# A change to a kernel

A Trainium2 kernel in Tile. Each change is traced through the code before it is run; then its result is given, and at the end why.

## The kernel

This version passes the check below. Parts that the changes do not touch are left out, as marked.

~~~python
from contextlib import ExitStack
import concourse.bass as bass
import concourse.tile as tile
from concourse import mybir
from concourse.masks import make_identity
from concourse._compat import with_exitstack
F32 = mybir.dt.float32
F16 = mybir.dt.float16
F32R = mybir.dt.float32r
BF16 = mybir.dt.bfloat16
I32 = mybir.dt.int32
AF = mybir.ActivationFunctionType
OP = mybir.AluOpType
AX = mybir.AxisListType
SLOPE = 0.2
EPS = 1e-5
ROUND = 1.5 * 2 ** 23
TINY = 1.1754943508222875e-38
def weave(main, n, side, m):
    done = 0
    for i, _ in enumerate(main):
        while done < m * (i + 1) // n:
            next(side, None)
            done += 1
    for _ in side:
        pass
def rows_of(ap, parts, n, offset=0):
    return bass.AP(tensor=ap.tensor, offset=ap.offset + offset, ap=[[0, parts], [1, n]])
@with_exitstack
def tile_sorted_graph(
    ctx: ExitStack,
    tc: tile.TileContext,
# ... lines 33 to 46 left out
):
    nc = tc.nc
    N, D = x.shape
    E = src.shape[0]
    NE = gate_W.shape[1]
    T = 125
    NT = N // T
    KF = D // 128
# ... lines 55 to 58 left out
    NB = (E + 127) // 128
    NC = (NB + 127) // 128
    ND, BITS = 5, 3
    SC = N // ND
    SB = SC // T
    assert SC == SB * T
    def edge(t, side):
        q = t / NT
        return E * q + side * 5.0 * (E * q * (1 - q)) ** 0.5
    window = [(max(0, int(edge(t, -1) // 128)), min(NB - 1, int((edge(t + 1, 1) - 1) // 128)))
              for t in range(NT)]
    assert (E // 32) << (BITS * (ND - 1)) < 1 << 24 or \
        max(hi - lo + 1 for lo, hi in window) * 128 << (BITS * (ND - 1)) <= 1 << 24
    const = ctx.enter_context(tc.tile_pool(name="const", bufs=1))
    adj = ctx.enter_context(tc.tile_pool(name="adj", bufs=1))
    node = ctx.enter_context(tc.tile_pool(name="node", bufs=NT))
    small = ctx.enter_context(tc.tile_pool(name="small", bufs=4))
    psum = ctx.enter_context(tc.tile_pool(name="psum", bufs=8, space=bass.MemoryType.PSUM))
    def bank(name):
        return psum.tile([128, 512], F32, name=name, tag="bank")
    def node_tile(name, pool, dtype=F32):
        return pool.tile([T, D], dtype, name=name, tag="node")
    def split(v, name, pool, relu=False):
        hi = node_tile(name + "_hi", pool, F32R)
        nc.scalar.activation(hi, v, AF.Relu if relu else AF.Copy)
        lo = node_tile(name + "_lo", pool, F32R)
        if relu:
            nc.vector.scalar_tensor_tensor(lo, v, 0.0, hi.bitcast(F32), op0=OP.max, op1=OP.subtract)
        else:
            nc.vector.tensor_sub(lo, v, hi.bitcast(F32))
        return hi, lo
    def load_w(w, name, pool):
        t = pool.tile([128, KF, D], F32, name=name, tag="w")
        nc.sync.dma_start(t, w.rearrange("(k p) n -> p k n", p=128))
        return t
    ident = const.tile([128, 128], F32, name="ident")
    make_identity(nc, ident)
    ones = const.tile([128, 128], F32, name="ones")
    nc.vector.memset(ones, 1.0)
    eps = const.tile([128, 1], F32, name="eps")
    nc.vector.memset(eps, EPS)
    blT = const.tile([128, 2 * NE * KF], F32, name="blT")
    gw_sb = const.tile([128, KF, NE], F32, name="gw_sb")
    gb = const.tile([T, NE], F32, name="gb")
    inv_col = const.tile([T, NT], F32, name="inv_col")
    deg = const.tile([T, NT], F32, name="deg")
    sums = const.tile([T, ND * len(chunks)], F32, name="sums")
    AT = adj.tile([T, NT, N], F32R, name="AT")
    AT32 = AT.bitcast(F32)
    def norms(tiles):
        n = len(tiles)
        mv = small.tile([T, NT, 2], F32, name="mv")
        for i, xt in enumerate(tiles):
            st = small.tile([T, 6], F32, name="st")
            nc.vector.bn_stats(st, xt)
            nc.vector.bn_aggr(mv[:, i, :], st)
        rs = small.tile([T, NT], F32, name="rs")
        nc.scalar.activation(rs[:, :n], mv[:, :n, 1], AF.Sqrt, bias=eps[:T, :])
        nc.vector.reciprocal(rs[:, :n], rs[:, :n])
        return [(mv[:, i, 0:1], rs[:, i:i + 1]) for i in range(n)]
    def normalize(o, xt, norm):
        nc.vector.tensor_scalar(o, xt, norm[0], norm[1], op0=OP.subtract, op1=OP.mult)
    def transposed(o, hT):
        p = bank("p_t")
        pv = p.rearrange("p (k n) -> p k n", k=KF)
        for k in range(KF):
            nc.tensor.transpose(pv[:, k, :T], o[:, k * 128:(k + 1) * 128], ident[:T, :T])
        nc.scalar.activation(hT, pv[:, :, :T], AF.Relu)
    def as_rows(p, columns):
        for i, s in enumerate(columns):
            nc.tensor.transpose(p[:, i * T:(i + 1) * T], s.to_broadcast([T, 128]), ident[:T, :T])
    att = tc.alloc_tile_pool(name="att", bufs=NT, side="right")
    sdb = att.tile([T, N], F32, name="sdb", bufs=1)
    gat = tc.alloc_tile_pool(name="gat", bufs=3, side="right")
    build = tc.alloc_tile_pool(name="build", bufs=1, side="right")
    hot = tc.alloc_tile_pool(name="hot", bufs=2, side="right")
    prep = tc.alloc_tile_pool(name="prep", bufs=1)
    raws = {}
    for name, ap in (("dst", dst), ("src", src)):
        raw = prep.tile([128, NC, 128], I32, name=f"raw_{name}")
# ... lines 139 to 149 left out
    NI = N + 128 - T
    iota = build.tile([128, NI], F16, name="iota")
    nc.gpsimd.iota(iota, pattern=[[1, NI]], base=0, channel_multiplier=0,
                   allow_small_or_imprecise_dtypes=True)
    SW = SC + 2
    RING = max(hi - lo + 1 for lo, hi in window) + 4
    ring = build.tile([128, RING, SW], BF16, name="ring")
    nc.gpsimd.memset(ring, 1.0)
    xs = []
    for t in range(NT):
        xt = node_tile(f"x{t}", node)
        nc.sync.dma_start(xt, x[t * T:(t + 1) * T, :])
        xs.append(xt)
    HD = D // 2
    W_sb = build.tile([128, KF, 2, HD + 1], F32, name="W_sb")
    for k in range(KF):
        nc.sync.dma_start(W_sb[:, k, :, :HD],
                          W[k * 128:(k + 1) * 128, :].rearrange("p (h n) -> p h n", h=2))
    a_b = prep.tile([128, 2, 2, HD], F32, name="a_b")
    nc.sync.dma_start(a_b.rearrange("p a h n -> p (a h n)"), rows_of(a, 128, 2 * D))
    bw_b = build.tile([128, 2, HD + 1], F32, name="bw_b")
    for h in range(2):
        nc.sync.dma_start(bw_b[:, h, :HD], rows_of(b_w, 128, HD, offset=h * HD))
    ba_b = prep.tile([128, 1], F32, name="ba_b")
    nc.sync.dma_start(ba_b, rows_of(b_a, 128, 1))
    nc.sync.dma_start(gw_sb, gate_W.rearrange("(k p) e -> p k e", p=128))
    nc.sync.dma_start(gb, rows_of(gate_b, T, NE))
    bl_sb = prep.tile([2 * NE * KF, 128], F32, name="bl_sb")
    nc.sync.dma_start(bl_sb, bl.rearrange("e l (m p) -> (e l m) p", p=128))
    idx = {}
    for name in ("dst", "src"):
        f = prep.tile([128, NC, 128], F32, name=f"f_{name}")
# ... lines 182 to 185 left out
        i = build.tile([128, NC * 128], F32, name=f"i_{name}")
        nc.vector.tensor_copy(i, p[:, :NC * 128])
        idx[name] = i
    low = build.tile([128, NC * 128], F32, name="low")
    val = build.tile([128, NC * 128], I32, name="val")
    q = prep.tile([128, NC * 128], F32, name="q")
    shift = 0.5 - 0.5 / SC
    nc.vector.tensor_scalar(q, idx["src"], 1.0 / SC, -shift, op0=OP.mult, op1=OP.add)
    nc.vector.tensor_scalar(q, q, ROUND, -ROUND, op0=OP.add, op1=OP.add)
    nc.vector.scalar_tensor_tensor(low, q, float(-SC), idx["src"], op0=OP.mult, op1=OP.add)
    nc.vector.tensor_scalar(val, q, float(BITS), 127.0, op0=OP.mult, op1=OP.add)
    nc.vector.tensor_scalar(val, val, 23, None, op0=OP.logical_shift_left)
    val = val.bitcast(F32)
    for half in range(2):
        junk = prep.tile([128, 2, HD], F32, name="junk", bufs=2)
        for k in range(KF):
            nc.vector.scalar_tensor_tensor(junk, W_sb[:, k, :, :HD], 1.0, a_b[:, half, :, :],
                                           op0=OP.mult, op1=OP.mult,
                                           accum_out=W_sb[:, k, half, HD:])
        nc.vector.scalar_tensor_tensor(junk, bw_b[:, :, :HD], 1.0, a_b[:, half, :, :],
                                       op0=OP.mult, op1=OP.mult, accum_out=bw_b[:, half, HD:])
    nc.vector.tensor_add(bw_b[:, 1, HD:], bw_b[:, 1, HD:], ba_b)
    p = bank("p_bl")
    nc.tensor.transpose(p[:, :2 * NE * KF], bl_sb, ident[:2 * NE * KF, :2 * NE * KF])
    nc.vector.tensor_copy(blT, p[:, :2 * NE * KF])
    hW = []
    xnorms = []
    def project(t):
        if t % 5 == 0:
            xnorms.extend(norms(xs[t:t + 5]))
        xn = hot.tile([T, D], F32, name="xn")
        normalize(xn, xs[t], xnorms[t])
        hT = hot.tile([128, KF, T], F32, name="hT")
        transposed(xn, hT)
        yield
        h = att.tile([T, 2, HD + 1], F32, name=f"hW{t}", tag="hW")
        for half in range(2):
            p = bank("p_h")
            for k in range(KF):
                nc.tensor.matmul(p[:T, :HD + 1], hT[:, k, :], W_sb[:, k, half, :],
                                 start=(k == 0), stop=(k == KF - 1))
            nc.vector.tensor_add(h[:, half, :], p[:T, :HD + 1], bw_b[:T, half, :])
        hW.append(h)
        yield
    def score_rows(ci):
        (t0, t1), c = chunks[ci], cols[ci]
        p = bank("p_row")
        as_rows(p, [hW[t][:, 0, HD:] for t in range(t0, t1)])
        nc.scalar.copy(sdb[:, c], p[:T, :(t1 - t0) * T])
    made = set()
    def count(ci):
        (t0, t1), c = chunks[ci], cols[ci]
        n = c.stop - c.start
        packT = hot.tile([T, SB, 512], I32, name="packT")
        for t in range(t0, t1):
            lo, hi = window[t]
            nb = hi - lo + 1
            hd = hot.tile([128, RING - 4, 128], BF16, name="hd")
            nc.vector.tensor_tensor(
                hd[:, :nb, :], iota[:, None, t * T:t * T + 128].to_broadcast([128, nb, 128]),
                idx["dst"][:, lo:hi + 1, None].to_broadcast([128, nb, 128]), op=OP.is_equal)
            yield
            p = bank("p_a")
            for j in range(lo, hi + 1):
                hs = ring[:, j % RING, :]
                if j not in made:
                    nc.vector.tensor_scalar(hs[:, :SC], iota[:, :SC], low[:, j:j + 1],
                                            val[:, j:j + 1], op0=OP.is_equal, op1=OP.mult)
                    made.add(j)
                nc.tensor.matmul(p[:, :SW], hd[:, j - lo, :], hs, start=(j == lo), stop=(j == hi))
                if (j - lo) % 4 == 3 and j < hi:
                    yield
            pack = hot.tile([T, SC], F32, name="pack")
            nc.scalar.copy(pack, p[:T, :SC])
            nc.scalar.copy(deg[:, t:t + 1], p[:T, SC:SC + 1])
            yield
            p = bank("p_x")
            for b in range(SB):
                nc.tensor.transpose(p[:T, b * T:(b + 1) * T], pack[:, b * T:(b + 1) * T],
                                    ident[:T, :T])
            nc.scalar.copy(packT[:, :, (t - t0) * T:(t - t0 + 1) * T],
                           p[:T, :SC].rearrange("p (b n) -> p b n", b=SB))
        for d in range(ND):
            dig = hot.tile([T, SB, 512], I32, name="dig")
            if d < ND - 1:
                nc.vector.tensor_scalar(dig[:, :, :n], packT[:, :, :n], BITS * d, (1 << BITS) - 1,
                                        op0=OP.logical_shift_right, op1=OP.bitwise_and)
            else:
                nc.vector.tensor_scalar(dig[:, :, :n], packT[:, :, :n], BITS * d, None,
                                        op0=OP.logical_shift_right)
            k = ci * ND + d
            nc.scalar.activation(AT[:, d * SB:(d + 1) * SB, c], dig[:, :, :n], AF.Copy,
                                 accum_out=sums[:, k:k + 1])
            yield
    def attend(ci):
        (t0, t1), c = chunks[ci], cols[ci]
        n = c.stop - c.start
        po = [bank("p_o") for _ in range(t0, t1)]
        den = gat.tile([T, 512], F32, name="den", bufs=2)
        ls = {}
        for s in range(NT + 1):
            if s < NT:
                z = gat.tile([T, 512], F32, name="z")
                nc.scalar.activation(z[:, :n], sdb[:, c], AF.Identity, bias=hW[s][:, 1, HD:])
                l = ls[s] = gat.tile([T, 512], F32, name="l")
                nc.vector.scalar_tensor_tensor(l[:, :n], z[:, :n], SLOPE, z[:, :n],
                                               op0=OP.mult, op1=OP.max)
                nc.scalar.activation(l[:, :n], l[:, :n], AF.Exp)
                yield
            if s > 0:
                P = gat.tile([T, 512], F32, name="P")
                nc.vector.tensor_mul(P[:, :n], ls.pop(s - 1)[:, :n], AT32[:, s - 1, c])
                if s == 1:
                    nc.gpsimd.tensor_copy(den[:, :n], P[:, :n])
                else:
                    nc.gpsimd.tensor_add(den[:, :n], den[:, :n], P[:, :n])
                for i in range(t1 - t0):
                    nc.tensor.matmul(po[i][:T, :], P[:, i * T:(i + 1) * T], hW[s - 1][:, :, :HD],
                                     start=(s == 1), stop=(s == NT))
                yield
        p = bank("p_den")
        for i in range(t1 - t0):
            nc.tensor.matmul(p[:T, i:i + 1], den[:, i * T:(i + 1) * T], ones[:T, :1],
                             start=True, stop=True)
        rden = small.tile([T, 4], F32, name="rden")
        nc.vector.tensor_scalar(rden[:, :t1 - t0], p[:T, :t1 - t0], TINY, None, op0=OP.max)
# ... lines 312 to 315 left out
        yield
    def second_norm(ci):
        (t0, t1), c = chunks[ci], cols[ci]
        p = bank("p_deg")
# ... lines 320 to 323 left out
        for t, norm in zip(range(t0, t1), found):
# ... lines 325 to 329 left out
            yield
    def gate(t):
        for k in range(KF):
            nc.tensor.matmul(pg[:, t, :], h2T[:, k, t * T:(t + 1) * T], gw_sb[:, k, :],
                             start=(k == 0), stop=(k == KF - 1))
        yield
    def in_turn(*tasks):
        for t in tasks:
            yield from t
    prep.release()
    def steps(ci):
        blocks = [window[t][1] - window[t][0] + 1 for t in range(*chunks[ci])]
        return sum(2 + (nb - 1) // 4 for nb in blocks) + ND
# ... lines 343 to 347 left out
    nc.vector.tensor_scalar(inv_col, deg, 1.0, None, op0=OP.max)
    nc.vector.reciprocal(inv_col, inv_col)
    nc.vector.tensor_reduce(sums[:, :1], sums, axis=AX.X, op=OP.add)
    p = bank("p_sum")
    nc.tensor.matmul(p[:T, :1], ones[:T, :T], sums[:, :1], start=True, stop=True)
    nc.vector.tensor_copy(total, p[:1, :1])
    hot.release()
    build.release()
    feat = ctx.enter_context(tc.tile_pool(name="feat", bufs=1))
    h2T = feat.tile([128, KF, N], F32, name="h2T", tag="feat")
    h2 = [None] * NT
    halves = tc.alloc_tile_pool(name="halves", bufs=2 * NT)
    inv = halves.tile([128, N], F32, name="inv", bufs=1)
# ... lines 361 to 363 left out
    early = range(chunks[2][0])
    weave(second_norm(2), 1 + 2 * (NT - len(early)), in_turn(*(gate(t) for t in early)), len(early))
    for t in range(len(early), NT):
        for _ in gate(t):
            pass
    gat.release()
    att.release()
    g = const.tile([T, NT, NE], F32, name="g")
    nc.vector.tensor_tensor(g, pg, gb[:, None, :].to_broadcast([T, NT, NE]), op=OP.add)
    gm = const.tile([T, NT], F32, name="gm")
    nc.vector.tensor_reduce(gm, g, axis=AX.X, op=OP.max)
    nc.vector.tensor_tensor(g, g, gm[:, :, None].to_broadcast([T, NT, NE]), op=OP.subtract)
    nc.scalar.activation(g, g, AF.Exp)
    nc.vector.tensor_reduce(gm, g, axis=AX.X, op=OP.add)
    nc.vector.reciprocal(gm, gm)
    nc.vector.tensor_tensor(g, g, gm[:, :, None].to_broadcast([T, NT, NE]), op=OP.mult)
    rank = const.tile([T, NE, NT], F32, name="rank")
    for e in range(NE):
        nc.vector.memset(rank[:, e, :], float(NE - 1 - e))
    for e in range(NE):
        for f in range(e + 1, NE):
            ge = small.tile([T, NT], F32, name="ge")
            nc.vector.tensor_tensor(ge, g[:, :, e], g[:, :, f], op=OP.is_ge)
            nc.vector.tensor_sub(rank[:, e, :], rank[:, e, :], ge)
            nc.vector.tensor_add(rank[:, f, :], rank[:, f, :], ge)
    gw = const.tile([T, NE, NT], F32, name="gw")
    for e in range(NE):
        nc.vector.scalar_tensor_tensor(gw[:, e, :], rank[:, e, :], 2.0, g[:, :, e],
                                       op0=OP.is_lt, op1=OP.mult)
    late = ctx.enter_context(tc.tile_pool(name="late", bufs=KF, side="right"))
    wts = ctx.enter_context(tc.tile_pool(name="wts", bufs=3, side="right"))
    agT = [late.tile([128, N], F32, name="agT") for _ in range(KF)]
    thirds = [slice(0, 418), slice(418, 834), slice(834, N)]
    for c in thirds:
        n = c.stop - c.start
        for m in range(KF):
            p = bank("p_ag")
            for s in range(NT):
                for i in range(2):
                    nc.tensor.matmul(p[:, :n], h2[s][i][:, m * 128:(m + 1) * 128], AT[:, s, c],
                                     start=(s == 0 and i == 0), stop=(s == NT - 1 and i == 1))
            nc.vector.tensor_mul(agT[m][:, c], p[:, :n], inv[:, c])
    halves.release()
    halves = ctx.enter_context(tc.tile_pool(name="halves2", bufs=2 * NT))
    late_node = ctx.enter_context(tc.tile_pool(name="late_node", bufs=5))
    for e in range(NE):
        wl0, wr0 = load_w(Wl[e, 0], "wl0", wts), load_w(Wr[e, 0], "wr0", wts)
        h1T = [late.tile([128, N], F32, name="h1T") for _ in range(KF)]
        for c in thirds:
            n = c.stop - c.start
            for m in range(KF):
                ms = slice(m * 128, (m + 1) * 128)
                p = bank("p_1")
                for k in range(KF):
                    nc.tensor.matmul(p[:, :n], wr0[:, k, ms], h2T[:, k, c], start=(k == 0),
                                     stop=False)
                for k in range(KF):
                    nc.tensor.matmul(p[:, :n], wl0[:, k, ms], agT[k][:, c], start=False,
                                     stop=(k == KF - 1))
                col = (2 * e) * KF + m
                nc.scalar.activation(h1T[m][:, c], p[:, :n], AF.Relu, bias=blT[:, col:col + 1])
        wl1, wr1 = load_w(Wl[e, 1], "wl1", wts), load_w(Wr[e, 1], "wr1", wts)
        b1 = node_tile("b1", late_node)
        nc.sync.dma_start(b1, rows_of(bl[e, 1], T, D))
        us = []
        for s in range(NT):
            p = bank("p_u")
            for k in range(KF):
                nc.tensor.matmul(p[:T, :], h1T[k][:, s * T:(s + 1) * T], wl1[:, k, :],
                                 start=(k == 0), stop=(k == KF - 1))
            us.append(split(p[:T, :], "u", halves))
        for t in range(NT):
            ts = slice(t * T, (t + 1) * T)
            p = bank("p_r")
            for k in range(KF):
                nc.tensor.matmul(p[:T, :], h1T[k][:, ts], wr1[:, k, :], start=(k == 0),
                                 stop=(k == KF - 1))
            own = node_tile("own", late_node)
            nc.vector.tensor_add(own, p[:T, :], b1)
            p = bank("p_2")
            for s in range(NT):
                for i in range(2):
                    nc.tensor.matmul(p[:T, :], AT[:, s, ts], us[s][i],
                                     start=(s == 0 and i == 0), stop=(s == NT - 1 and i == 1))
            y = node_tile("y", late_node)
            nc.vector.scalar_tensor_tensor(y, p[:T, :], inv_col[:, t:t + 1], own,
                                           op0=OP.mult, op1=OP.add)
            nc.scalar.activation(y, y, AF.Relu, scale=gw[:, e, t:t + 1])
            nc.gpsimd.tensor_add(xs[t], xs[t], y)
            if e == NE - 1:
                nc.sync.dma_start(out[t * T:(t + 1) * T, :], xs[t])
@with_exitstack
def tile_any_graph(
    ctx: ExitStack,
    tc: tile.TileContext,
    x: bass.AP,
# ... lines 460 to 471 left out
):
    nc = tc.nc
    N, D = x.shape
    E = src.shape[0]
    NE = gate_W.shape[1]
    T = 125
    NT = N // T
    KF = D // 128
# ... lines 480 to 483 left out
    JE = E // 128
    tail = E - JE * 128
    NJ = JE + (tail > 0)
    const = ctx.enter_context(tc.tile_pool(name="const", bufs=1))
    adj = ctx.enter_context(tc.tile_pool(name="adj", bufs=1))
    node = ctx.enter_context(tc.tile_pool(name="node", bufs=3 * NT))
    feat = ctx.enter_context(tc.tile_pool(name="feat", bufs=KF))
    wts = ctx.enter_context(tc.tile_pool(name="wts", bufs=3))
    small = ctx.enter_context(tc.tile_pool(name="small", bufs=4))
    psum = ctx.enter_context(tc.tile_pool(name="psum", bufs=8, space=bass.MemoryType.PSUM))
    def bank(name):
        return psum.tile([128, 512], F32, name=name, tag="bank")
    def node_tile(name):
        return node.tile([T, D], F32, name=name, tag="node")
    def load_w(w, name):
        t = wts.tile([128, KF, D], F32, name=name, tag="w")
        nc.sync.dma_start(t, w.rearrange("(k p) n -> p k n", p=128))
        return t
    ident = const.tile([128, 128], F32, name="ident")
    make_identity(nc, ident)
    ones = const.tile([128, 128], F32, name="ones")
    nc.vector.memset(ones, 1.0)
    blT = const.tile([128, 2 * NE * KF], F32, name="blT")
    gw_sb = const.tile([128, KF, NE], F32, name="gw_sb")
    gb = const.tile([T, NE], F32, name="gb")
    s_dst = const.tile([T, NT], F32, name="s_dst")
    s_src = const.tile([T, NT], F32, name="s_src")
    sdb = const.tile([T, N], F32, name="sdb")
    AT = [adj.tile([T, N], F32, name=f"AT{s}") for s in range(NT)]
    degp = const.tile([T, N], F32, name="degp")
    def layernorm(xt, o):
        st = small.tile([T, 6], F32, name="st")
        nc.vector.bn_stats(st, xt)
        mv = small.tile([T, 2], F32, name="mv")
        nc.vector.bn_aggr(mv, st)
        sd = small.tile([T, 1], F32, name="sd")
        nc.vector.tensor_scalar(sd, mv[:, 1:2], EPS, None, op0=OP.add)
        nc.scalar.activation(sd, sd, AF.Sqrt)
        rs = small.tile([T, 1], F32, name="rs")
        nc.vector.reciprocal(rs, sd)
        nc.vector.tensor_scalar(o, xt, mv[:, 0:1], rs, op0=OP.subtract, op1=OP.mult)
    def transposed(o, t, hT):
        p = bank("p_t")
        pv = p.rearrange("p (k n) -> p k n", k=KF)
        for k in range(KF):
            nc.tensor.transpose(pv[:, k, :T], o[:, k * 128:(k + 1) * 128], ident[:T, :T])
        for k in range(KF):
            nc.scalar.activation(hT[k][:, t * T:(t + 1) * T], pv[:, k, :T], AF.Relu)
    with tc.tile_pool(name="build", bufs=1) as build, tc.tile_pool(name="hot", bufs=4) as hot:
        idx = {}
        for name, ap in (("dst", dst), ("src", src)):
            raw = build.tile([128, JE], I32, name=f"raw_{name}")
            nc.sync.dma_start(raw, ap[:JE * 128].rearrange("(p j) -> p j", p=128))
            f = build.tile([128, NJ], F32, name=f"f_{name}")
            if tail:
                rt = build.tile([tail, 1], I32, name=f"tail_{name}")
# ... lines 540 to 544 left out
        NI = N + 6
        iota = build.tile([128, NI], F16, name="iota")
        nc.gpsimd.iota(iota, pattern=[[1, NI]], base=0, channel_multiplier=0,
                       allow_small_or_imprecise_dtypes=True)
        xs = []
# ... lines 550 to 554 left out
        bw_b = build.tile([T, D], F32, name="bw_b")
        nc.sync.dma_start(bw_b, rows_of(b_w, T, D))
        a_b = build.tile([T, 2 * D], F32, name="a_b")
        nc.sync.dma_start(a_b, rows_of(a, T, 2 * D))
        ba_b = build.tile([T, 1], F32, name="ba_b")
# ... lines 560 to 562 left out
        bl_sb = build.tile([2 * NE * KF, 128], F32, name="bl_sb")
        nc.sync.dma_start(bl_sb, bl.rearrange("e l (m p) -> (e l m) p", p=128))
        hW = []
        def project():
            hT = [feat.tile([128, N], F32, name="hT", tag="feat") for _ in range(KF)]
            p = bank("p_bl")
            nc.tensor.transpose(p[:, :2 * NE * KF], bl_sb, ident[:2 * NE * KF, :2 * NE * KF])
            nc.vector.tensor_copy(blT, p[:, :2 * NE * KF])
            for t in range(NT):
                xn = hot.tile([T, D], F32, name="xn", bufs=2)
                layernorm(xs[t], xn)
                transposed(xn, t, hT)
            for t in range(NT):
                p = bank("p_h")
                for k in range(KF):
                    nc.tensor.matmul(p[:T, :], hT[k][:, t * T:(t + 1) * T], W_sb[:, k, :],
                                     start=(k == 0), stop=(k == KF - 1))
                h = node_tile(f"hW{t}")
                nc.vector.tensor_add(h, p[:T, :], bw_b)
                hW.append(h)
                for s, half in ((s_dst, 0), (s_src, 1)):
                    junk = hot.tile([T, D], F32, name="junk", bufs=2)
                    nc.vector.scalar_tensor_tensor(junk, h, 1.0, a_b[:, half * D:(half + 1) * D],
                                                   op0=OP.mult, op1=OP.mult,
                                                   accum_out=s[:, t:t + 1])
            nc.vector.tensor_scalar(s_src, s_src, ba_b, None, op0=OP.add)
            for (t0, t1), c in zip(chunks, cols):
                p = bank("p_row")
                for t in range(t0, t1):
                    nc.tensor.transpose(p[:T, (t - t0) * T:(t - t0 + 1) * T],
                                        s_dst[:, t:t + 1].to_broadcast([T, T]), ident[:T, :T])
                nc.scalar.copy(sdb[:, c], p[:T, :(t1 - t0) * T])
        SW = 2 * T + 4
        for g in range(NT // 2):
            pa = [[bank("p_a") for _ in cols] for _ in range(2)]
            for j in range(NJ):
                hs = hot.tile([128, SW], F16, name="hs")
                nc.vector.tensor_scalar(hs, iota[:, g * 2 * T:g * 2 * T + SW],
                                        idx["src"][:, j:j + 1], None, op0=OP.is_equal)
                hd = hot.tile([128, N], F16, name="hd")
# ... lines 603 to 618 left out
    h2T = [feat.tile([128, N], F32, name="h2T", tag="feat") for _ in range(KF)]
    h2 = [None] * NT
    with tc.tile_pool(name="gat", bufs=3) as gat:
        for ci, ((t0, t1), c) in enumerate(zip(chunks, cols)):
            n = (t1 - t0) * T
            po = [bank("p_o") for _ in range(t0, t1)]
            den = gat.tile([T, 512], F32, name="den", bufs=2)
            for s in range(NT):
                z = gat.tile([T, 512], F32, name="z")
                nc.scalar.activation(z[:, :n], sdb[:, c], AF.Identity, bias=s_src[:, s:s + 1])
                l = gat.tile([T, 512], F32, name="l")
# ... lines 630 to 632 left out
                P = gat.tile([T, 512], F32, name="P")
# ... lines 634 to 643 left out
            inv = gat.tile([T, 512], F32, name="inv", bufs=1)
# ... lines 645 to 650 left out
            rden = small.tile([T, 4], F32, name="rden")
# ... lines 652 to 671 left out
    g = const.tile([T, NT, NE], F32, name="g")
    nc.vector.tensor_tensor(g, pg, gb[:, None, :].to_broadcast([T, NT, NE]), op=OP.add)
    gm = const.tile([T, NT], F32, name="gm")
    nc.vector.tensor_reduce(gm, g, axis=AX.X, op=OP.max)
    nc.vector.tensor_tensor(g, g, gm[:, :, None].to_broadcast([T, NT, NE]), op=OP.subtract)
    nc.scalar.activation(g, g, AF.Exp)
    nc.vector.tensor_reduce(gm, g, axis=AX.X, op=OP.add)
    nc.vector.reciprocal(gm, gm)
    nc.vector.tensor_tensor(g, g, gm[:, :, None].to_broadcast([T, NT, NE]), op=OP.mult)
    rank = const.tile([T, NE, NT], F32, name="rank")
    for e in range(NE):
        nc.vector.memset(rank[:, e, :], float(NE - 1 - e))
    for e in range(NE):
        for f in range(e + 1, NE):
            ge = small.tile([T, NT], F32, name="ge")
# ... lines 687 to 689 left out
    gw = const.tile([T, NE, NT], F32, name="gw")
# ... lines 691 to 693 left out
    late = ctx.enter_context(tc.tile_pool(name="late", bufs=KF))
    agT = [late.tile([128, N], F32, name="agT") for _ in range(KF)]
# ... lines 696 to 703 left out
    for e in range(NE):
        wl0, wr0 = load_w(Wl[e, 0], "wl0"), load_w(Wr[e, 0], "wr0")
        h1T = [late.tile([128, N], F32, name="h1T") for _ in range(KF)]
# ... lines 707 to 719 left out
        wl1, wr1 = load_w(Wl[e, 1], "wl1"), load_w(Wr[e, 1], "wr1")
        b1 = node_tile("b1")
        nc.sync.dma_start(b1, rows_of(bl[e, 1], T, D))
        us = []
# ... lines 724 to 745 left out
def tile_gat_then_moe_sage(ctx: ExitStack, tc: tile.TileContext, *args):
    nc = tc.nc
    flag = ctx.enter_context(tc.tile_pool(name="flag", bufs=1))
    total = flag.tile([1, 1], I32, name="total")
    tile_sorted_graph(tc, *args, total)
    E = args[1].shape[0]
    counted = nc.values_load(total[:1, :1], min_val=0, max_val=1 << 24,
                             skip_runtime_bounds_check_because="it is compared, and addresses nothing")
    with tc.If(counted != E):
        tile_any_graph(tc, *args)
_INS = ["x", "src", "dst", "L0_gnn_W", "L0_gnn_b_w", "L0_gnn_a", "L0_gnn_b_a", "L1_gnn_gate_W",
        "L1_gnn_gate_b", "L1_gnn_Wl", "L1_gnn_bl", "L1_gnn_Wr"]
_OUT = ((1250, 512), "float32")
def kernel(**inputs):
# ... lines 760 to 766 left out
    for name in _INS:
        v = _np.ascontiguousarray(inputs[name])
        arrays[f"in_{name}_dram"] = v
        args.append(nc.dram_tensor(f"in_{name}_dram", v.shape, _mybir.dt.from_np(v.dtype),
                                   kind="ExternalInput").ap())
    args.append(nc.dram_tensor("out_dram", _OUT[0], _mybir.dt.from_np(_np.dtype(_OUT[1])),
# ... lines 773 to 778 left out
~~~

## The check

Each version is built for the chip and then run in the instruction-level simulator with its race detector on. The run must end, and the outputs must be finite and agree with the reference within bounds. A version can fail by a data race, a semaphore race, a deadlock, NaN or inf, wrong values, a read of memory that it has not written, or a refusal by the build. The simulator fills memory that was never written with NaN and refuses most reads of bytes that still belong to an earlier tile. Tile gives a tile its slot at its first write; tiles of one tag take their slots in the order in which the code first writes them, while other ready work may be reordered; a deadlock over slots is found when the kernel is built. The race detector takes semaphore waits and drains, with what follows from them, as order. Queue order serves between TensorE's matmuls and transposes, except in the row-tile case below; on another engine it does not order a compute instruction's write after an earlier compute instruction's read, whatever the distance. It also counts as data races, when nothing orders them, two engines on one PSUM bank and 32-partition quadrant, reads included; two matmuls from different row tiles of one tiling mode into one bank and quadrant; and two Pool instructions in which different Q7 cores both read or both write the same 16 partitions, the cores being counted from each operand's start partition. A wait on an engine's compute instruction covers its earlier compute instructions. Most reads of SBUF or PSUM bytes last written under another tensor's name are refused, padding included.

## Change 1, to the kernel above

~~~diff
--- before.py
+++ after.py
@@ -9,6 +9,7 @@
 F32R = mybir.dt.float32r
 BF16 = mybir.dt.bfloat16
 I32 = mybir.dt.int32
+U32 = mybir.dt.uint32
 AF = mybir.ActivationFunctionType
 OP = mybir.AluOpType
 AX = mybir.AxisListType
@@ -70,9 +71,11 @@
     assert (E // 32) << (BITS * (ND - 1)) < 1 << 24 or \
         max(hi - lo + 1 for lo, hi in window) * 128 << (BITS * (ND - 1)) <= 1 << 24
     const = ctx.enter_context(tc.tile_pool(name="const", bufs=1))
-    adj = ctx.enter_context(tc.tile_pool(name="adj", bufs=1))
-    node = ctx.enter_context(tc.tile_pool(name="node", bufs=NT))
     small = ctx.enter_context(tc.tile_pool(name="small", bufs=4))
+    dram = ctx.enter_context(tc.tile_pool(name="dram", bufs=1, space=bass.MemoryType.DRAM))
+    feat = ctx.enter_context(tc.tile_pool(name="feat", bufs=1, side="right"))
+    adj = tc.alloc_tile_pool(name="adj", bufs=1)
+    node = tc.alloc_tile_pool(name="node", bufs=NT)
     psum = ctx.enter_context(tc.tile_pool(name="psum", bufs=8, space=bass.MemoryType.PSUM))
     def bank(name):
         return psum.tile([128, 512], F32, name=name, tag="bank")
@@ -91,18 +94,26 @@
         t = pool.tile([128, KF, D], F32, name=name, tag="w")
         nc.sync.dma_start(t, w.rearrange("(k p) n -> p k n", p=128))
         return t
+    SLOTS = 128
+    NS = -(-N // SLOTS)
+    packs = dram.tile([N, SC], F32, name="packs")
+    slots = dram.tile([SLOTS * NE * NS, 4], F32, name="slots")
     ident = const.tile([128, 128], F32, name="ident")
     make_identity(nc, ident)
     ones = const.tile([128, 128], F32, name="ones")
     nc.vector.memset(ones, 1.0)
     eps = const.tile([128, 1], F32, name="eps")
     nc.vector.memset(eps, EPS)
-    blT = const.tile([128, 2 * NE * KF], F32, name="blT")
     gw_sb = const.tile([128, KF, NE], F32, name="gw_sb")
     gb = const.tile([T, NE], F32, name="gb")
     inv_col = const.tile([T, NT], F32, name="inv_col")
     deg = const.tile([T, NT], F32, name="deg")
     sums = const.tile([T, ND * len(chunks)], F32, name="sums")
+    ones_h = const.tile([128, 128], BF16, name="ones_h")
+    nc.vector.memset(ones_h, 1.0)
+    many = const.tile([1, NE], I32, name="many")
+    slot = const.tile([SLOTS, NE * NS, 4], F32, name="slot")
+    reads = const.tile([SLOTS, NE * NS], U32, name="reads")
     AT = adj.tile([T, NT, N], F32R, name="AT")
     AT32 = AT.bitcast(F32)
     def norms(tiles):
@@ -127,8 +138,9 @@
     def as_rows(p, columns):
         for i, s in enumerate(columns):
             nc.tensor.transpose(p[:, i * T:(i + 1) * T], s.to_broadcast([T, 128]), ident[:T, :T])
-    att = tc.alloc_tile_pool(name="att", bufs=NT, side="right")
-    sdb = att.tile([T, N], F32, name="sdb", bufs=1)
+    att = tc.alloc_tile_pool(name="att", bufs=1, side="right")
+    sdb = att.tile([T, N], F32, name="sdb")
+    hW = feat.tile([T, NT, 2, D // 2 + 1], F32, name="hW", tag="second")
     gat = tc.alloc_tile_pool(name="gat", bufs=3, side="right")
     build = tc.alloc_tile_pool(name="build", bufs=1, side="right")
     hot = tc.alloc_tile_pool(name="hot", bufs=2, side="right")
@@ -153,8 +165,21 @@
                    allow_small_or_imprecise_dtypes=True)
     SW = SC + 2
     RING = max(hi - lo + 1 for lo, hi in window) + 4
-    ring = build.tile([128, RING, SW], BF16, name="ring")
+    first = feat.tile([128, KF * N], F32, name="first", tag="first")
+    ring = first[:, :RING * SW // 2].bitcast(BF16).rearrange("p (r n) -> p r n", r=RING)
+    spare = first[:, RING * SW // 2:]
     nc.gpsimd.memset(ring, 1.0)
+    empty = spare[:, 2 * D:2 * D + NE * NS * 4].bitcast(I32).rearrange("p (j w) -> p j w", w=4)
+    nc.gpsimd.memset(empty, 0)
+    nc.gpsimd.memset(empty[:, :, 0], N)
+    rec = const.tile([T, 2, NT, 4], F32, name="rec")
+    nc.gpsimd.memset(rec, 0.0)
+    for r in range(2):
+        nc.gpsimd.iota(rec.bitcast(I32)[:, r, :, 0], pattern=[[T, NT]], base=0, channel_multiplier=1)
+    before = const.tile([T, T], BF16, name="before")
+    nc.gpsimd.memset(before, 1.0)
+    nc.gpsimd.affine_select(before, before, pattern=[[1, T]], compare_op=OP.is_gt, fill=0.0, base=0,
+                            channel_multiplier=-1)
     xs = []
     for t in range(NT):
         xt = node_tile(f"x{t}", node)
@@ -165,7 +190,7 @@
     for k in range(KF):
         nc.sync.dma_start(W_sb[:, k, :, :HD],
                           W[k * 128:(k + 1) * 128, :].rearrange("p (h n) -> p h n", h=2))
-    a_b = prep.tile([128, 2, 2, HD], F32, name="a_b")
+    a_b = spare[:, :2 * D].rearrange("p (a h n) -> p a h n", a=2, h=2)
     nc.sync.dma_start(a_b.rearrange("p a h n -> p (a h n)"), rows_of(a, 128, 2 * D))
     bw_b = build.tile([128, 2, HD + 1], F32, name="bw_b")
     for h in range(2):
@@ -174,8 +199,8 @@
     nc.sync.dma_start(ba_b, rows_of(b_a, 128, 1))
     nc.sync.dma_start(gw_sb, gate_W.rearrange("(k p) e -> p k e", p=128))
     nc.sync.dma_start(gb, rows_of(gate_b, T, NE))
-    bl_sb = prep.tile([2 * NE * KF, 128], F32, name="bl_sb")
-    nc.sync.dma_start(bl_sb, bl.rearrange("e l (m p) -> (e l m) p", p=128))
+    nc.sync.dma_start(slots.rearrange("(p j) w -> p (j w)", p=SLOTS),
+                      empty.rearrange("p j w -> p (j w)").bitcast(F32))
     idx = {}
     for name in ("dst", "src"):
         f = prep.tile([128, NC, 128], F32, name=f"f_{name}")
@@ -197,7 +222,7 @@
     nc.vector.tensor_scalar(val, val, 23, None, op0=OP.logical_shift_left)
     val = val.bitcast(F32)
     for half in range(2):
-        junk = prep.tile([128, 2, HD], F32, name="junk", bufs=2)
+        junk = prep.tile([128, 2, HD], F32, name="junk")
         for k in range(KF):
             nc.vector.scalar_tensor_tensor(junk, W_sb[:, k, :, :HD], 1.0, a_b[:, half, :, :],
                                            op0=OP.mult, op1=OP.mult,
@@ -205,10 +230,6 @@
         nc.vector.scalar_tensor_tensor(junk, bw_b[:, :, :HD], 1.0, a_b[:, half, :, :],
                                        op0=OP.mult, op1=OP.mult, accum_out=bw_b[:, half, HD:])
     nc.vector.tensor_add(bw_b[:, 1, HD:], bw_b[:, 1, HD:], ba_b)
-    p = bank("p_bl")
-    nc.tensor.transpose(p[:, :2 * NE * KF], bl_sb, ident[:2 * NE * KF, :2 * NE * KF])
-    nc.vector.tensor_copy(blT, p[:, :2 * NE * KF])
-    hW = []
     xnorms = []
     def project(t):
         if t % 5 == 0:
@@ -218,19 +239,18 @@
         hT = hot.tile([128, KF, T], F32, name="hT")
         transposed(xn, hT)
         yield
-        h = att.tile([T, 2, HD + 1], F32, name=f"hW{t}", tag="hW")
+        h = hW[:, t]
         for half in range(2):
             p = bank("p_h")
             for k in range(KF):
                 nc.tensor.matmul(p[:T, :HD + 1], hT[:, k, :], W_sb[:, k, half, :],
                                  start=(k == 0), stop=(k == KF - 1))
             nc.vector.tensor_add(h[:, half, :], p[:T, :HD + 1], bw_b[:T, half, :])
-        hW.append(h)
         yield
     def score_rows(ci):
         (t0, t1), c = chunks[ci], cols[ci]
         p = bank("p_row")
-        as_rows(p, [hW[t][:, 0, HD:] for t in range(t0, t1)])
+        as_rows(p, [hW[:, t, 0, HD:] for t in range(t0, t1)])
         nc.scalar.copy(sdb[:, c], p[:T, :(t1 - t0) * T])
     made = set()
     def count(ci):
@@ -258,6 +278,7 @@
             pack = hot.tile([T, SC], F32, name="pack")
             nc.scalar.copy(pack, p[:T, :SC])
             nc.scalar.copy(deg[:, t:t + 1], p[:T, SC:SC + 1])
+            nc.sync.dma_start(packs[t * T:(t + 1) * T, :], pack)
             yield
             p = bank("p_x")
             for b in range(SB):
@@ -286,7 +307,7 @@
         for s in range(NT + 1):
             if s < NT:
                 z = gat.tile([T, 512], F32, name="z")
-                nc.scalar.activation(z[:, :n], sdb[:, c], AF.Identity, bias=hW[s][:, 1, HD:])
+                nc.scalar.activation(z[:, :n], sdb[:, c], AF.Identity, bias=hW[:, s, 1, HD:])
                 l = ls[s] = gat.tile([T, 512], F32, name="l")
                 nc.vector.scalar_tensor_tensor(l[:, :n], z[:, :n], SLOPE, z[:, :n],
                                                op0=OP.mult, op1=OP.max)
@@ -300,7 +321,7 @@
                 else:
                     nc.gpsimd.tensor_add(den[:, :n], den[:, :n], P[:, :n])
                 for i in range(t1 - t0):
-                    nc.tensor.matmul(po[i][:T, :], P[:, i * T:(i + 1) * T], hW[s - 1][:, :, :HD],
+                    nc.tensor.matmul(po[i][:T, :], P[:, i * T:(i + 1) * T], hW[:, s - 1, :, :HD],
                                      start=(s == 1), stop=(s == NT))
                 yield
         p = bank("p_den")
@@ -353,8 +374,7 @@
     nc.vector.tensor_copy(total, p[:1, :1])
     hot.release()
     build.release()
-    feat = ctx.enter_context(tc.tile_pool(name="feat", bufs=1))
-    h2T = feat.tile([128, KF, N], F32, name="h2T", tag="feat")
+    h2T = feat.tile([128, KF, N], F32, name="h2T", tag="first")
     h2 = [None] * NT
     halves = tc.alloc_tile_pool(name="halves", bufs=2 * NT)
     inv = halves.tile([128, N], F32, name="inv", bufs=1)
@@ -368,6 +388,8 @@
             pass
     gat.release()
     att.release()
+    for t in range(NT):
+        nc.sync.dma_start(out[t * T:(t + 1) * T, :], xs[t])
     g = const.tile([T, NT, NE], F32, name="g")
     nc.vector.tensor_tensor(g, pg, gb[:, None, :].to_broadcast([T, NT, NE]), op=OP.add)
     gm = const.tile([T, NT], F32, name="gm")
@@ -386,13 +408,54 @@
             nc.vector.tensor_tensor(ge, g[:, :, e], g[:, :, f], op=OP.is_ge)
             nc.vector.tensor_sub(rank[:, e, :], rank[:, e, :], ge)
             nc.vector.tensor_add(rank[:, f, :], rank[:, f, :], ge)
-    gw = const.tile([T, NE, NT], F32, name="gw")
-    for e in range(NE):
-        nc.vector.scalar_tensor_tensor(gw[:, e, :], rank[:, e, :], 2.0, g[:, :, e],
-                                       op0=OP.is_lt, op1=OP.mult)
-    late = ctx.enter_context(tc.tile_pool(name="late", bufs=KF, side="right"))
-    wts = ctx.enter_context(tc.tile_pool(name="wts", bufs=3, side="right"))
-    agT = [late.tile([128, N], F32, name="agT") for _ in range(KF)]
+    chosen = const.tile([T, NE, NT], BF16, name="chosen")
+    nc.vector.tensor_scalar(chosen, rank, 2.0, None, op0=OP.is_lt)
+    def number_slots():
+        p = bank("p_n")
+        nc.tensor.matmul(p[:T, :NE * NT], before, chosen.rearrange("p e t -> p (e t)"),
+                         start=True, stop=True)
+        nc.tensor.matmul(p[:T, NE * NT:2 * NE * NT], ones_h[:T, :T],
+                         chosen.rearrange("p e t -> p (e t)"), start=True, stop=True)
+        pv = p[:T, :2 * NE * NT].rearrange("p (a e t) -> p a e t", a=2, e=NE)
+        off = const.tile([T, NE, NT + 1], F32, name="off")
+        nc.vector.memset(off[:, :, 0], 0.0)
+        for t in range(NT):
+            nc.vector.tensor_add(off[:, :, t + 1], off[:, :, t], pv[:, 1, :, t])
+        nc.vector.tensor_copy(many, off[:1, :, NT])
+        at = const.tile([T, NE, NT], F32, name="at")
+        nc.vector.tensor_add(at, pv[:, 0], off[:, :, :NT])
+        qt = const.tile([T, NE, NT], F32, name="qt")
+        nc.vector.tensor_scalar(qt, at, 1.0 / SLOTS, -(0.5 - 0.25 / SLOTS), op0=OP.mult, op1=OP.add)
+        nc.vector.tensor_scalar(qt, qt, ROUND, -ROUND, op0=OP.add, op1=OP.add)
+        nc.vector.tensor_scalar(qt, qt, float(1 - SLOTS * NE * NS), None, op0=OP.mult)
+        nc.vector.scalar_tensor_tensor(at, at, float(NE * NS), qt, op0=OP.mult, op1=OP.add)
+        for e in range(1, NE):
+            nc.vector.tensor_scalar(at[:, e, :], at[:, e, :], float(e * NS), None, op0=OP.add)
+        where = const.tile([T, 2, NT], F32, name="where")
+        for r in range(2):
+            mine = const.tile([T, NE, NT], F32, name="mine")
+            nc.vector.scalar_tensor_tensor(mine, rank, float(r), at, op0=OP.is_equal, op1=OP.mult)
+            nc.vector.tensor_reduce(where[:, r, :], mine.rearrange("p e t -> p t e"), axis=AX.X,
+                                    op=OP.add)
+            nc.vector.scalar_tensor_tensor(mine.rearrange("p e t -> p t e"),
+                                           rank.rearrange("p e t -> p t e"), float(r), g,
+                                           op0=OP.is_equal, op1=OP.mult)
+            nc.vector.tensor_reduce(rec[:, r, :, 1], mine.rearrange("p e t -> p t e"), axis=AX.X,
+                                    op=OP.add)
+            nc.vector.tensor_copy(rec[:, r, :, 2], inv_col)
+        to = const.tile([T, 2, NT], U32, name="to")
+        nc.vector.tensor_copy(to, where)
+        for r in range(2):
+            for t in range(NT):
+                nc.gpsimd.indirect_dma_start(
+                    slots, bass.IndirectOffsetOnAxis(to[:, r, t:t + 1], 0), rec[:, r, t, :], None,
+                    bounds_check=SLOTS * NE * NS - 1, oob_is_err=False)
+        nc.sync.dma_start(slot.rearrange("p j w -> p (j w)"),
+                          slots.rearrange("(p j) w -> p (j w)", p=SLOTS))
+        nc.vector.tensor_scalar(reads, slot[:, :, 0].bitcast(I32), N - 1, None, op0=OP.min)
+    wts = ctx.enter_context(tc.tile_pool(name="wts", bufs=6, side="right"))
+    w0 = load_w(Wl[0, 0], "wl0", wts), load_w(Wr[0, 0], "wr0", wts)
+    agT = feat.tile([128, KF, N], F32, name="agT", tag="second")
     thirds = [slice(0, 418), slice(418, 834), slice(834, N)]
     for c in thirds:
         n = c.stop - c.start
@@ -402,56 +465,129 @@
                 for i in range(2):
                     nc.tensor.matmul(p[:, :n], h2[s][i][:, m * 128:(m + 1) * 128], AT[:, s, c],
                                      start=(s == 0 and i == 0), stop=(s == NT - 1 and i == 1))
-            nc.vector.tensor_mul(agT[m][:, c], p[:, :n], inv[:, c])
+            nc.vector.tensor_mul(agT[:, m, c], p[:, :n], inv[:, c])
+        if c is thirds[0]:
+            number_slots()
+    counts = [nc.values_load(many[:1, e:e + 1], min_val=0, max_val=N,
+                             skip_runtime_bounds_check_because="it is compared, and addresses nothing")
+              for e in range(NE)]
     halves.release()
-    halves = ctx.enter_context(tc.tile_pool(name="halves2", bufs=2 * NT))
-    late_node = ctx.enter_context(tc.tile_pool(name="late_node", bufs=5))
+    node.release()
+    adj.release()
+    h1p = ctx.enter_context(tc.tile_pool(name="h1p", bufs=2 * NT + 2))
+    rows = ctx.enter_context(tc.tile_pool(name="rows", bufs=4))
+    sel = ctx.enter_context(tc.tile_pool(name="sel", bufs=1))
+    class Ring:
+        def __init__(self, n, shape, dtype, name):
+            self.tiles = [sel.tile(shape, dtype, name=f"{name}{i}") for i in range(n)]
+            self.n = 0
+        def __call__(self):
+            self.n += 1
+            return self.tiles[(self.n - 1) % len(self.tiles)]
+    asels = Ring(3, [SLOTS, SC], F32, "asel")
+    packeds = Ring(2, [T, SB, SLOTS], I32, "packed")
+    digs = Ring(2, [T, SB, SLOTS], I32, "digs")
+    ASs = Ring(2, [T, NT, SLOTS], F32R, "AS")
+    hsels = Ring(3, [SLOTS, D], F32, "hsel")
+    rTs = Ring(2, [128, KF, SLOTS], F32, "rT")
+    gTs = Ring(2, [128, KF, SLOTS], F32, "gT")
+    aggs = Ring(2, [SLOTS, D], F32, "agg")
+    ys = Ring(3, [SLOTS, D], F32, "y")
+    def fetch_counts(j):
+        a = asels()
+        nc.gpsimd.indirect_dma_start(a, None, packs, bass.IndirectOffsetOnAxis(reads[:, j:j + 1], 0))
+        return a
+    def unpack(a):
+        p = bank("p_as")
+        pv = p[:T, :SB * SLOTS].rearrange("p (b n) -> p b n", b=SB)
+        for b in range(SB):
+            nc.tensor.transpose(pv[:, b, :], a[:, b * T:(b + 1) * T], ident)
+        packed = packeds()
+        nc.scalar.copy(packed, pv)
+        AS = ASs()
+        for d in range(ND):
+            dig = digs()
+            if d < ND - 1:
+                nc.vector.tensor_scalar(dig, packed, BITS * d, (1 << BITS) - 1,
+                                        op0=OP.logical_shift_right, op1=OP.bitwise_and)
+            else:
+                nc.vector.tensor_scalar(dig, packed, BITS * d, None, op0=OP.logical_shift_right)
+            nc.scalar.copy(AS[:, d * SB:(d + 1) * SB, :], dig)
+        return AS
+    def fetch_own(j, h1):
+        r = hsels()
+        nc.gpsimd.indirect_dma_start(r, None, h1, bass.IndirectOffsetOnAxis(reads[:, j:j + 1], 0))
+        return r
+    def features(v, ring, func):
+        p = bank("p_f")
+        pv = p.rearrange("p (k n) -> p k n", k=KF)
+        for k in range(KF):
+            nc.tensor.transpose(pv[:, k, :], v[:, k * 128:(k + 1) * 128], ident)
+        o = ring()
+        nc.scalar.activation(o, pv, func)
+        return o
     for e in range(NE):
-        wl0, wr0 = load_w(Wl[e, 0], "wl0", wts), load_w(Wr[e, 0], "wr0", wts)
-        h1T = [late.tile([128, N], F32, name="h1T") for _ in range(KF)]
-        for c in thirds:
-            n = c.stop - c.start
-            for m in range(KF):
-                ms = slice(m * 128, (m + 1) * 128)
-                p = bank("p_1")
-                for k in range(KF):
-                    nc.tensor.matmul(p[:, :n], wr0[:, k, ms], h2T[:, k, c], start=(k == 0),
-                                     stop=False)
-                for k in range(KF):
-                    nc.tensor.matmul(p[:, :n], wl0[:, k, ms], agT[k][:, c], start=False,
-                                     stop=(k == KF - 1))
-                col = (2 * e) * KF + m
-                nc.scalar.activation(h1T[m][:, c], p[:, :n], AF.Relu, bias=blT[:, col:col + 1])
+        wl0, wr0 = w0
         wl1, wr1 = load_w(Wl[e, 1], "wl1", wts), load_w(Wr[e, 1], "wr1", wts)
-        b1 = node_tile("b1", late_node)
-        nc.sync.dma_start(b1, rows_of(bl[e, 1], T, D))
-        us = []
-        for s in range(NT):
-            p = bank("p_u")
-            for k in range(KF):
-                nc.tensor.matmul(p[:T, :], h1T[k][:, s * T:(s + 1) * T], wl1[:, k, :],
-                                 start=(k == 0), stop=(k == KF - 1))
-            us.append(split(p[:T, :], "u", halves))
+        b0 = rows.tile([T, D], F32, name="b0", bufs=2)
+        nc.sync.dma_start(b0, rows_of(bl[e, 0], T, D))
+        b1 = rows.tile([SLOTS, D], F32, name="b1", bufs=2)
+        nc.sync.dma_start(b1, rows_of(bl[e, 1], SLOTS, D))
+        if e + 1 < NE:
+            w0 = load_w(Wl[e + 1, 0], "wl0", wts), load_w(Wr[e + 1, 0], "wr0", wts)
+        asel = {i: fetch_counts(e * NS + i) for i in range(2)}
+        h1 = dram.tile([N, D], F32, name="h1", bufs=2)
+        hs = []
         for t in range(NT):
             ts = slice(t * T, (t + 1) * T)
-            p = bank("p_r")
+            p = bank("p_1")
             for k in range(KF):
-                nc.tensor.matmul(p[:T, :], h1T[k][:, ts], wr1[:, k, :], start=(k == 0),
+                nc.tensor.matmul(p[:T, :], h2T[:, k, ts], wr0[:, k, :], start=(k == 0), stop=False)
+            for k in range(KF):
+                nc.tensor.matmul(p[:T, :], agT[:, k, ts], wl0[:, k, :], start=False,
                                  stop=(k == KF - 1))
-            own = node_tile("own", late_node)
-            nc.vector.tensor_add(own, p[:T, :], b1)
-            p = bank("p_2")
-            for s in range(NT):
-                for i in range(2):
-                    nc.tensor.matmul(p[:T, :], AT[:, s, ts], us[s][i],
-                                     start=(s == 0 and i == 0), stop=(s == NT - 1 and i == 1))
-            y = node_tile("y", late_node)
-            nc.vector.scalar_tensor_tensor(y, p[:T, :], inv_col[:, t:t + 1], own,
-                                           op0=OP.mult, op1=OP.add)
-            nc.scalar.activation(y, y, AF.Relu, scale=gw[:, e, t:t + 1])
-            nc.gpsimd.tensor_add(xs[t], xs[t], y)
-            if e == NE - 1:
-                nc.sync.dma_start(out[t * T:(t + 1) * T, :], xs[t])
+            v = rows.tile([T, D], F32, name="v")
+            nc.vector.tensor_add(v, p[:T, :], b0)
+            nc.sync.dma_start(h1[ts, :], v)
+            hs.append(split(v, "h1", h1p, relu=True))
+            if t == NT - 3:
+                AS = unpack(asel.pop(0))
+        own = fetch_own(e * NS, h1)
+        with ExitStack() as nest:
+            for i in range(NS):
+                nest.enter_context(tc.If(counts[e] > i * SLOTS))
+                j = e * NS + i
+                r, A = own, AS
+                if i + 1 < NS:
+                    own = fetch_own(j + 1, h1)
+                if i + 2 < NS:
+                    asel[i + 2] = fetch_counts(j + 2)
+                p = bank("p_s")
+                for s in range(NT):
+                    for f in range(2):
+                        nc.tensor.matmul(p, A[:, s, :], hs[s][f], start=(s == 0 and f == 0),
+                                         stop=(s == NT - 1 and f == 1))
+                agg = aggs()
+                nc.vector.tensor_scalar(agg, p, slot[:, j, 2:3], None, op0=OP.mult)
+                if i > 0:
+                    rT = features(r, rTs, AF.Relu)
+                if i + 1 < NS:
+                    AS = unpack(asel.pop(i + 1))
+                gT = features(agg, gTs, AF.Copy)
+                if i == 0:
+                    rT = features(r, rTs, AF.Relu)
+                p = bank("p_y")
+                for n, (fT, w) in enumerate(((gT, wl1), (rT, wr1)) if i == 0 else
+                                            ((rT, wr1), (gT, wl1))):
+                    for k in range(KF):
+                        nc.tensor.matmul(p, fT[:, k, :], w[:, k, :], start=(n == 0 and k == 0),
+                                         stop=(n == 1 and k == KF - 1))
+                y = ys()
+                nc.vector.tensor_add(y, p, b1)
+                nc.scalar.activation(y, y, AF.Relu, scale=slot[:, j, 1:2])
+                nc.gpsimd.indirect_dma_start(
+                    out, bass.IndirectOffsetOnAxis(slot[:, j, 0:1].bitcast(U32), 0), y, None,
+                    bounds_check=N - 1, oob_is_err=False, compute_op=OP.add)
 @with_exitstack
 def tile_any_graph(
     ctx: ExitStack,
~~~

### Trace

1. The diff, in order.
- `U32` is added. Pools: `dram` (DRAM) and `feat` (right side) are new or moved; `adj` and `node` become releasable.
- DRAM tiles `packs` [1250, 250] and `slots`. `blT` goes; `ones_h`, `many`, `slot`, `reads` arrive in `const`.
- `hW` becomes one `feat` tile, tag "second". `ring`, `a_b` and `empty` become views of `first`, tag "first".
- `rec` and `before` are built on Pool; `slots` is initialised from `empty`; `junk` has one buffer.
- `pack` is stored to `packs`; `h2T` takes tag "first"; `xs` is stored to `out` early.
- `number_slots` numbers the top-2 choices of each expert and scatters records. `agT` takes tag "second".
- `counts` are loaded to registers. Layer 1 runs per slot group of 128 in nested Ifs and accumulates into `out` by indirect DMA.

2. The views of `first`. It has KF*N = 5000 words. SC = 250, SW = 252, so a ring row is 126 words. E is not printed; with 16 edges per node, E = 20000 and the middle window (t = 4) runs from block 59 to 80, 22 blocks, RING = 26, so ring takes 3276 words. `spare` has 1724: `a_b` takes 1024 and `empty` NE*40 words, leaving room for NE up to 17. Disjoint and all under the name `first`. Column SC of the ring stays 1.0 from the memset and feeds `deg`. Closed for that E.

3. Does `h2T` land on live ring bytes? "first" has one slot, so `h2T`'s first write waits for every accessor of `first`, among them the count matmuls, the `a_b` reads and the store to `slots`. These all precede it in the code and none waits on `h2T`. `agT` likewise follows the last `attend` read of `hW`. No cycle of slots appears.

4. Pool stack order. Right: feat, att, gat, build, hot; releases are hot, build, gat, att, and then `wts` goes above feat. Left: const, small, adj, node, prep released, halves; releases are halves, node, adj. Last in, first out on both sides.

5. Space in the aggregation phase: AT 50016 + node 20480 + halves 40960 + inv 5024 + wts 6*8192 = 49152 + feat 20000 + 20576 gives 206208 B. The Trainium skill gives about 208 KiB usable, leaving about 6600 for const, small and flag. Fixed const is about 2336, small and flag about 1184 from printed tiles. The NE-dependent part is about 2016 for NE = 4 (total 5536, fits by about 1100) and about 3904 for NE = 8 (total 7424, over by about 800). NE is not printed. The old kernel's total with `halves2` and `late_node` was 50016 + 20480 + 40960 + 20000 + 40192 + 24576 + 10240 = 206464, with a smaller const. This stays open as a refusal risk that depends on NE.

6. Space in the last phase: h1p 22*2048 = 45056, rows 16384, sel about 42000, wts 49152, feat 40576: about 193200 plus const. Fits.

7. Slot numbers. `before` keeps 1 where m - p > 0, so the matmul counts earlier chosen nodes of the tile; `off` adds earlier tiles. The second `start=True` matmul in the bank clears bits, not data, and the first group is already complete. For `qt`: at = 0 gives -0.498, rounds to 0; 127 gives 0.494, 0; 128 gives 0.502, 1. Row = at*NE*NS + q*(1 - 128*NE*NS) = p*NE*NS + q, plus e*NS. For at = 128: p = 0, q = 1. Under 2^24, exact. Every chosen node gets its own row, and r = 0 and r = 1 fall in different experts.

8. Records. `rec` word 0 is an int32 node number T*t + p from iota; words 1 and 2 are gate and inverse degree; word 3 is zero from the memset. The memset and iota start at partition 0, so each Q7 core touches its own partitions. Slots never scattered hold N, 0, 0, 0 from `empty`. `reads` = min(word, N-1) stays in bounds. Are the index bits kept through fp32 tiles? They move only by DMA, and VectorE reads them as I32 below 2^24.

9. Selected layer, i = 0. `asel` holds groups 0 and 1; group 0 is unpacked at t = 7, group 2 is fetched into the third ring tile, and group 1 unpacked. Middle i = 5: fetches 7, unpacks 6. Last, i = 9: no fetch. The `own`, `asel` and `AS` tiles made in one If are consumed only in a deeper one, so a skipped If skips its consumer. `packs` row = dst, column = src mod 250; digit d and block b give source tile d*SB + b, the order of `hs`. The matmul is [125,128] by [125,512] in one bank.

10. Arithmetic of `split(..., relu=True)`: hi = rounded Relu(v), lo = max(v,0) - hi. `own` is v before Relu, and `features` with `AF.Relu` applies it. The output is Relu(gate*(agg·Wl + own·Wr + b1)); the gate is non-negative, so it equals gate*Relu. Bias `b0` replaces `blT`. Values agree.

11. Could the accumulate race? The skill's DMA page says an accumulating DMA loses a write landing in between, and duplicates in one DMA lose sums. Within one DMA real indices are distinct; index N exceeds `bounds_check=N - 1` and is dropped, and its y is 0 anyway. Between DMAs, and after the early stores of `xs`, Tile's access history gives write-after-write waits on `out`. `h1` and `packs` are DRAM tiles with tracked writes before the gathers. Both casting-free and on Pool, where the skill places accumulates.

12. Slots in Ifs. `w` has six: 2 + 2 + 2 for e = 0; e = 1's `wl1` pair reuses the layer-0 pair, whose matmuls precede. The next `w0` reuses tiles last read in e = 0's If, already closed. h1p's third tile of e = 1 waits likewise. Banks are taken and finished in order. No deadlock follows.

13. Operands: VectorE takes one PSUM input in each new instruction; Pool touches SBUF or DRAM only; `bitcast`s keep 4-byte width save the ring, whose count is doubled. Left-out lines of attend, kernel and second_norm could still use `hW` or `blT`; no guess is made.

14. Weighing. No fault is certain in the printed lines. The riskiest access is the accumulate into `out`, closed by distinct indices, the dropped index N and Tile's ordering. The main remaining risk is the tight space total of step 5, a refusal if NE is 8 or more, then an ordering gap at `out`. The forecast is a pass.

Verdict before the run: it passes the check (chance of passing: 69 in 100).

### Result

The version passed the check. It also gave the right result on a Trainium2 chip.

## Why change 1 passed

A near version deadlocked:

~~~text
DeadlockException: Deadlock detected!
Tile hsel_2394 (needed by I-2393, BassTileConditionalBlock from kernel.py::540) is waiting for a slot of tag 'hsel' (without tag= or offset=, a tile's tag is its name) of pool 'sel' (bufs=3); only 2 of that tag's slots are held (by hsel_2307, hsel_2312), but this control-flow block can't start until as many are free as its body uses.
If the tiles on a line above must be live at the same time, raise bufs= for their tag or give some of them another tag.
  line 894, in kernel: with _tile.TileContext(nc) as tc:
~~~

From that version to this one (the hunks that bear on the fault; 2 others are left out):

~~~diff
--- before.py
+++ after.py
@@ -477,7 +477,23 @@
     h1p = ctx.enter_context(tc.tile_pool(name="h1p", bufs=2 * NT + 2))
     rows = ctx.enter_context(tc.tile_pool(name="rows", bufs=4))
-    sel = ctx.enter_context(tc.tile_pool(name="sel", bufs=2))
+    sel = ctx.enter_context(tc.tile_pool(name="sel", bufs=1))
+    class Ring:
+        def __init__(self, n, shape, dtype, name):
+            self.tiles = [sel.tile(shape, dtype, name=f"{name}{i}") for i in range(n)]
+            self.n = 0
+        def __call__(self):
+            self.n += 1
+            return self.tiles[(self.n - 1) % len(self.tiles)]
+    asels = Ring(3, [SLOTS, SC], F32, "asel")
+    packeds = Ring(2, [T, SB, SLOTS], I32, "packed")
+    digs = Ring(2, [T, SB, SLOTS], I32, "digs")
+    ASs = Ring(2, [T, NT, SLOTS], F32R, "AS")
+    hsels = Ring(3, [SLOTS, D], F32, "hsel")
+    rTs = Ring(2, [128, KF, SLOTS], F32, "rT")
+    gTs = Ring(2, [128, KF, SLOTS], F32, "gT")
+    aggs = Ring(2, [SLOTS, D], F32, "agg")
+    ys = Ring(3, [SLOTS, D], F32, "y")
     def fetch_counts(j):
-        a = sel.tile([SLOTS, SC], F32, name="asel", bufs=3)
+        a = asels()
         nc.gpsimd.indirect_dma_start(a, None, packs, bass.IndirectOffsetOnAxis(reads[:, j:j + 1], 0))
         return a
@@ -500,13 +516,13 @@
         return AS
     def fetch_own(j, h1):
-        r = sel.tile([SLOTS, D], F32, name="hsel", bufs=3)
+        r = hsels()
         nc.gpsimd.indirect_dma_start(r, None, h1, bass.IndirectOffsetOnAxis(reads[:, j:j + 1], 0))
         return r
-    def features(v, name, func):
-        p = bank(f"p_{name}")
+    def features(v, ring, func):
+        p = bank("p_f")
         pv = p.rearrange("p (k n) -> p k n", k=KF)
         for k in range(KF):
             nc.tensor.transpose(pv[:, k, :], v[:, k * 128:(k + 1) * 128], ident)
-        o = sel.tile([128, KF, SLOTS], F32, name=name)
+        o = ring()
         nc.scalar.activation(o, pv, func)
         return o
@@ -567,5 +583,5 @@
                         nc.tensor.matmul(p, fT[:, k, :], w[:, k, :], start=(n == 0 and k == 0),
                                          stop=(n == 1 and k == KF - 1))
-                y = sel.tile([SLOTS, D], F32, name="y", bufs=3)
+                y = ys()
                 nc.vector.tensor_add(y, p, b1)
                 nc.scalar.activation(y, y, AF.Relu, scale=slot[:, j, 1:2])
~~~

The riskiest place is a tile written in one nested If and read in the next. `own = fetch_own(j + 1, h1)` is issued inside group i and consumed as `r` inside group i + 1, while the `tc.If(counts[e] > i * SLOTS)` blocks are scheduled as units.

In the near version each call made a fresh `sel.tile(...)`. The message states the rule: the control-flow block "can't start until as many are free as its body uses". Tag `hsel` had bufs=3, with two slots held by hsel_2307 and hsel_2312. One was free, and the block could not start. Likely one of the held tiles is the `own` fetched before the outermost If, which group 0's body reads, so it could not be released first.

The passing version makes the tiles once, before the expert loop: `hsels = Ring(3, [SLOTS, D], F32, "hsel")` with `sel` at bufs=1. `return self.tiles[(self.n - 1) % len(self.tiles)]` hands out the same tiles again. Each has its own name, hence its own tag with one slot, so a first write inside a block finds that slot free and later uses ask for none. Reuse then becomes a write after earlier reads of one tile, which Tile orders by its access history. Three `hsel` buffers suffice: group i reads one while group i + 1's fetch fills another.

`asel`, `AS`, `rT` and the rest got the same change; only `hsel` is named in the message.

The trace in hindsight. The pass was foreseen, but the real risk was barely examined: step 12, "Slots in Ifs", discusses `w`, h1p and banks, never the `sel` Ring or the rule that a block needs its slots free before it starts. Step 9 saw tiles crossing Ifs but tested only skipping.

Step 5: "about 2336" for fixed const is the sum of the printed tiles, each padded to 32 bytes, with three chunks assumed; its "refusal risk" is settled by the build. Step 2 rests on an assumed E, and step 5 leaves NE open. Step 13 names left-out lines.

Step 12: "e = 1's `wl1` pair reuses the layer-0 pair" holds: six loads precede it.

The result settles the space doubt and the ordering at `out` for this run, on simulator and chip.

To carry over. When tiles are fetched in one Tile If and read in a nested one, check for each tag that the block can have the slots its body uses before it starts, or that the tiles are made once outside, each under a tag of its own, and reused.
